# A change to a kernel

A Trainium2 kernel in raw Bass. Each change is traced through the code before it is run; then its result is given, and at the end why.

## The inputs

From the reference program:

~~~python
kernel_name = 'mk_seq_postln_d1_jaxref_r8_d1e1ea'
~~~

The reference program's inputs, by name, type and shape:

~~~text
L0_attn_x: float32 [2, 1024, 256]
L0_attn_wq_w: float32 [256, 256]
L0_attn_wq_b: float32 [256]
L0_attn_wk_w: float32 [64, 256]
L0_attn_wk_b: float32 [64]
L0_attn_wv_w: float32 [64, 256]
L0_attn_wv_b: float32 [64]
L0_attn_cp_w: float32 [256, 256]
L0_attn_cp_b: float32 [256]
L0_ffn_gate_w: float32 [16, 256]
L0_ffn_gate_b: float32 [16]
L0_ffn_w1_shared: float32 [256, 176]
L0_ffn_w2_shared: float32 [176, 256]
L0_ffn_w3_shared: float32 [256, 176]
L0_ffn_w1_routed: float32 [16, 256, 176]
L0_ffn_w2_routed: float32 [16, 176, 256]
L0_ffn_w3_routed: float32 [16, 256, 176]
~~~

## The kernel

This version passes the check below. Parts that the changes do not touch are left out, as marked.

~~~python
from contextlib import ExitStack
import concourse.bass as bass
import numpy as np
from concourse import mybir
F32 = mybir.dt.float32
F32R = mybir.dt.float32r
BF16 = mybir.dt.bfloat16
U16 = mybir.dt.uint16
U32 = mybir.dt.uint32
ALU = mybir.AluOpType
ACT = mybir.ActivationFunctionType
AX_X = mybir.AxisListType.X
P = 128
B, T, C = 2, 1024, 256
NH, G = 16, 4
NKV = NH // G
HD = C // NH
KVW = NKV * HD
KC = C // P
TT = T // P
HALF = 512
NHALF = T // HALF
TH = HALF // P
NE, HID, TOPK = 16, 176, 4
# ... lines 25 to 31 left out
GROUPS = B * T // HALF
PROBROWS = 3 * NE
PAIRS = ((0, 0), (0, 1), (0, 2), (1, 0), (1, 1), (2, 0))
ROWS = len(PAIRS) * HD
MROWS = 2
QROWS = ROWS + MROWS
NSLOT = 3
# ... lines 39 to 45 stand in the diff
REG = B * T + P
META = 3 * TOPK
ROW = C + META
NTILE = 2 * -(-(B * T * TOPK // P + NE) // 2)
NRP = NTILE // 2
NSHP = NT // 2
# ... lines 52 to 54 left out
FAR = B * T * TOPK
NXS, NYS, NSEL, AHEAD = 3, 2, 6, 3
NSCAT = 8
HEADGROUPS = [(b, q, g) for b in range(B) for q in range(NHALF) for g in range(NKV)]
NK = len(HEADGROUPS)
def max_units(q):
    if q:
        return [(i, (h,), c, HALF, c0) for i in range(TH, TT) for h in range(G) for c0, c in ((0, HALF), (HALF, (i + 1) * P - HALF))]
    units = [(0, (0, 1, 2, 3), P, P, 0)] + [(1, (h, h + 1), 2 * P, 2 * P, 0) for h in (0, 2)]
    units += [(i, (h,), (i + 1) * P, HALF, 0) for i in (2, 3) for h in range(G)]
    return units
# ... lines 66 to 75 stand in the diff
def rows_items(b, q):
    items = []
    for s in range(TH + 3):
        for lag, name in ((0, "yT"), (1, "cp"), (2, "ln"), (3, "x1T")):
            if 0 <= s - lag < TH:
                items.append((name, b, q * TH + s - lag))
    items += [("gate", b, q), ("route", b, q), ("rank", b, q)]
    return items + ([("list", 0)] if (b, q) == (B - 1, NHALF - 2) else [])
S_KINDS = ("proj", "v", "smax", "mrow", "norm", "cp", "gate", "rank", "list")
T_KINDS = ("wT", "xT", "st", "yT", "x1T")
STEPS = [(k, n) for k, (_, q, _) in enumerate(HEADGROUPS) for n in range(len(exp_steps(q)))]
# ... lines 87 to 90 left out
def span(kind, item):
    if kind == "xT":
        return 0.44, 0.48, 0
    if kind == "proj":
# ... lines 95 to 97 left out
    if kind == "smax":
        q = HEADGROUPS[item[1]][1]
        i, heads, n, _, c0 = max_units(q)[item[2]]
        extra = 0.7 if item[2] == len(max_units(q)) - 1 else 0
        return len(heads) * (n / 2400 + (0.062 if c0 + n == (i + 1) * P else 0.009)), 0, (len(heads) * n + 65) / 960 + extra
    if kind == "mrow":
        return 0.15, 0, 0.3
    if kind in ("st", "pv"):
        n = HALF - exp_steps(HEADGROUPS[item[1]][1])[item[2]][1]
# ... lines 107 to 113 stand in the diff
    return ("st", k, len(exp_steps(HEADGROUPS[k][1])) - 1, G - 1)
def weight_units():
    after = {("wA", 0, 3): [("evac", 0)]}
    units = [("wA", 3 * c, min(3 * c + 3, NX)) for c in range(6)]
    units += [("wB", 3 * c, min(3 * c + 3, NX)) for c in range(6)]
    units += [("wU", e) for e in range(10)]
    projected = [("split", B - 1, m, half) for m in range(KC + 1) for half in range(NHALF)] + [("v", B - 1), ("wT", 3)]
    after[("wB", 0, 3)] = projected
    after[("wU", 1)] = [("kload", B - 1, half) for half in range(NHALF)]
    after[("wU", 2)] = [("pv", NK // B - 1, len(exp_steps(1)) - 1)]
    after[("wU", 5)] = [("qload", s) for s in range(NK // 2)]
# ... lines 125 to 134 stand in the diff
        need = []
        if kind == "proj":
            _, b, m, half = item
            need = [("xT", b, KC - 1, half), ("wT", 1)]
            if b:
                need += [("kload", b - 1, half), ("qload", 2 * half), ("qload", 2 * half + 1)]
        elif kind == "v":
            need = [("xT", item[1], KC - 1, NHALF - 1), ("wT", 2)]
        elif kind == "xT" and item[1]:
            need = [("v", item[1] - 1), ("proj", item[1] - 1, KC, 1)]
        elif kind == "split":
            need = [("proj",) + item[1:]]
        elif kind == "kload":
            need = [("split", item[1], 0, item[2])]
            if item[1:] == (0, 0):
                need.append(("split", 0, 1, 0))
        elif kind == "qload":
            s = item[1]
            b, q, g = HEADGROUPS[2 * s]
            need = [("split", b, 1 + g // 2, q)]
            if s >= NSLOT:
                last = 2 * (s - NSLOT) + 1
                need.append(("st", last, len(exp_steps(HEADGROUPS[last][1])) - 1, G - 1))
# ... lines 158 to 163 stand in the diff
                need.append(("mrow", item[1] - 1))
        elif kind == "st":
            _, k, n, h = item
            need = [("mrow", k)]
            step = STEP_NO[(k, n)]
            if step >= NPROB:
                need.append(("pv",) + STEPS[step - NPROB])
        elif kind == "pv":
            _, k, n = item
            need = [("st", k, n, G - 1), ("v", HEADGROUPS[k][0])]
            if n == 0 and k:
                need.append(("evac", k - 1))
        elif kind == "evac":
            need = [("pv", item[1], len(exp_steps(HEADGROUPS[item[1]][1])) - 1)]
            if item[1] >= 2:
                need.append(("norm", item[1] - 2))
        elif kind == "norm":
            need = [("evac", item[1])]
            b, q, _ = HEADGROUPS[item[1]]
            if b:
                need.append(("yT", b - 1, q * TH + TH - 1))
        elif kind == "yT":
            _, b, i = item
            need = [("norm", (b * NHALF + i // TH) * NKV + NKV - 1)]
        elif kind == "cp":
            need = [("yT",) + item[1:], ("wT", 3)]
        elif kind == "ln":
            need = [("cp",) + item[1:]]
        elif kind == "x1T":
            need = [("ln",) + item[1:]]
        elif kind == "gate":
            need = [("x1T", item[1], item[2] * TH + TH - 1)]
        elif kind == "route":
            need = [("gate",) + item[1:]]
        elif kind == "rank":
            need = [("route",) + item[1:]]
        elif kind == "list":
            need = [("rank", B - 1, NHALF - 2)]
# ... lines 202 to 223 left out
    def put(item):
# ... lines 225 to 239 left out
        if kind in ("split", "cp") or kind == "st" and item[3] == G - 1 and exp_steps(HEADGROUPS[item[1]][1])[item[2]][2]:
# ... lines 241 to 248 left out
        elif kind in ("kload", "qload"):
            clock["sp"] = end = t if item == ("qload", 0) else t + 0.65 * len(PAIRS)
            end += LAND
        elif kind == "mrow":
            clock["sp"] = max(clock["sp"], end) + 0.65
            end = clock["sp"] + LAND - 0.65
        elif kind in ("ln", "gate"):
            clock["sp"] = max(clock["sp"], end) + 0.65
        done[item] = end
        seq.append(item)
        if kind == "rank":
            scatters.extend((end, ("scat",) + item[1:] + (n,)) for n in range(TH * TOPK))
    def scatter():
        at_, item = scatters.pop(0)
        seq.append(item)
        clock["pool"] = max(clock["pool"], at_) + 1.05
    def behind(last):
        busy = clock["pe"]
        if background and (last or clock["sp"] <= busy and len(parts) < 3
                           and all(done.get(n, busy + 1.0) <= busy for n in background[0][1])):
            u = background.pop(0)[0]
            if u == ("wB", 0, 3):
                clock["pool"] = max(clock["pool"], clock["pe"]) + 3.7
                seq.append(("wzero",))
            clock["sp"] = max(clock["sp"], clock["pe"]) + (2.6 if u[0] == "wB" else 1.3)
            seq.append(("wload",) + u)
            parts.append((clock["sp"] + LAND_W, u))
        if lows and (last or lows[0][0] <= busy and clock["dve"] <= busy + 0.3):
            u = lows.pop(0)[1]
# ... lines 278 to 285 stand in the diff
                lows.append((clock["act"] + HOP, u))
            else:
                clock["pool"] = max(clock["pool"], clock["act"]) + 1.7
            seq.append(("wsplit",) + u)
        if scatters and (last or max(scatters[0][0], clock["pool"]) <= busy + 1.0):
            scatter()
    exps = [("st", k, n, h) for k, n in STEPS for h in range(G)]
    pvs = [("pv", k, n) for k, n in STEPS]
    loads = []
    for s in range(NK // 2):
        b, q, g = HEADGROUPS[2 * s]
        if g == 0:
            loads.append(("kload", b, q))
# ... lines 299 to 316 stand in the diff
        found = []
        for rank, stream in enumerate(streams):
            if at[rank] == len(stream):
                continue
            item = stream[at[rank]]
# ... lines 322 to 324 left out
            wait = max(0.0, t - clock["pe"])
            for engine, kinds in (("act", ("split", "evac")), ("dve", ("ln", "route"))):
                if item[0] in kinds:
                    wait = max(0.0, ready(item) - max(clock[engine], clock["pe"]))
            if stream is ahead and at[-1] < len(exps) and clock["dve"] - clock["pe"] > pace:
                wait = max(wait, 0.3)
            found.append((wait if wait > 0.05 else 0.0, rank))
        return sorted(found)
    def take(rank):
        item = streams[rank][at[rank]]
        at[rank] += 1
        put(item)
        for e, busy in enumerate(span(item[0], item)):
            left[e] -= busy
        behind(False)
    def kept():
        return (dict(clock), {k: list(v[-4:]) for k, v in rings.items()}, len(seq), list(at), list(left),
                [list(v) for v in (background, parts, lows, scatters)])
    def back(state):
        clock.update(state[0])
        for k, v in state[1].items():
            rings[k][:] = v
        for item in seq[state[2]:]:
# ... lines 348 to 373 left out
    while background or parts or lows or scatters:
# ... lines 375 to 377 left out
def rows_steps():
    b, q = B - 1, NHALF - 1
    steps = []
    for s in range(TH + 3):
        steps.append([(name, b, q * TH + s - lag) for lag, name in ((0, "yT"), (1, "cp"), (2, "ln"), (3, "x1T"))
# ... lines 383 to 385 left out
SEQ = plan()
# ... lines 387 to 393 left out
S_NO, T_NO = count(*S_KINDS), count(*T_KINDS)
BEFORE_LATE = {"S": sum(i[0] in S_KINDS for i in SEQ), "T": sum(i[0] in T_KINDS for i in SEQ)}
PV_NO, EVAC_NO = count("pv"), count("evac")
PROJ_NO, CP_NO, LN_NO = count("proj"), count("cp"), count("ln")
SEL_NO = {item: n + 1 for n, item in enumerate(
    i for i in SEQ if i[0] == "st" and i[3] == G - 1 and exp_steps(HEADGROUPS[i[1]][1])[i[2]][2])}
# ... lines 400 to 406 stand in the diff
AORDER = [u for u in WORDER if u[0] != "wB"]
BORDER = [u for u in WORDER if u[0] == "wB"]
def attention_moe(nc, x, wq_w, wq_b, wk_w, wk_b, wv_w, wv_b, cp_w, cp_b, gate_w, gate_b,
                  w1_shared, w2_shared, w3_shared, w1_routed, w2_routed, w3_routed,
                  rot_q, rot_k, expert_of, iota_e, out):
    xs_dram = nc.dram_tensor("xs_scratch", (NX * REG, ROW), F32, kind="Internal").ap()
    y4_dram = nc.dram_tensor("y4_scratch", (FAR, C), F32, kind="Internal").ap()
    ctx = ExitStack()
    with ctx:
        def sem(name):
            return ctx.enter_context(nc.semaphore(name))
# ... lines 418 to 420 left out
        def sb(name, shape, dt=F32):
            width = 2 if dt is BF16 else 4
            size = -(-int(np.prod(shape[1:])) * width // 32) * 32
# ... lines 424 to 431 left out
        ones_b = sb("ones_b", [P, P], BF16)
# ... lines 433 to 437 left out
        gb_b = sb("gb_b", [P, NE])
        iota_b = sb("iota_b", [P, NE])
        regb = sb("regb", [P, NE])
        m128 = sb("m128", [P, NE])
        one16 = sb("one16", [P, NE])
        base = sb("base", [P, NE])
# ... lines 444 to 494 left out
        weights = place[0]
        wB = sb("wB", [P, NX, C], F32R)
# ... lines 497 to 509 left out
        wq_n = sb("wq_n", [P, KC, C])
        wk_n = sb("wk_n", [KVW, C])
# ... lines 512 to 514 left out
        rq = sb("rq", [P, KC, P])
        rk = sb("rk", [KVW, KVW])
        bq_n = sb("bq_n", [P, KC])
        bk_n = sb("bk_n", [KVW, 1])
# ... lines 519 to 524 left out
        xT = sb("xT", [P, KC, T])
        rest = sb("rest", [P, NREST, HALF])
        kp = sb("kp", [KVW, 3, T], BF16)
        KS = [sb("KS0", [QROWS, NKV, T], BF16)]
        V = [sb("V0", [P, TT, NKV, 2 * HD])]
# ... lines 530 to 534 left out
        KS.append(sb("KS1", [QROWS, NKV, T], BF16))
        V.append(sb("V1", [P, TT, NKV, 2 * HD]))
        y = [sb(f"y{i}", [P, TH, C]) for i in range(2)]
        O = sb("O", [P, 2, HALF])
        yT = sb("yT", [P, 2, KC, P])
# ... lines 540 to 551 left out
        psG = pb("psG", [P, 2, 2, P], F32, moe)
        psR2 = pb("psR2", [P, HALF], F32, moe)
        psY = pb("psY", [P, 2, HALF], F32, moe)
        moe.close()
        att = ExitStack()
        psS = pb("psS", [P, 4, HALF], F32, att)
# ... lines 558 to 569 stand in the diff
        s_T = sem("s_T")
        s_Tfree = sem("s_Tfree")
        s_part1 = sem("s_part1")
        s_part2 = sem("s_part2")
        s_part3 = sem("s_part3")
        s_kload = [[sem(f"s_kload{b}_{h}") for h in range(NHALF)] for b in range(B)]
# ... lines 576 to 646 left out
        def loads_of(u):
            return {"wA": 2 if u[1] == 0 else 1, "wB": 4 if u[1] == 0 else 2, "wU": 2}[u[0]]
        @block.sync
        def _(sp):
            def xload(b, half):
                t0 = b * T + half * HALF
# ... lines 653 to 670 stand in the diff
            def queries_part(s, part):
                b, q, g = HEADGROUPS[2 * s]
                m = g // 2
                sp.wait_ge((s_part1, s_part2, s_part3)[part], PROJ_NO[("proj", b, 1 + m, q)])
                for a, pair in enumerate(PAIRS):
                    if pair[0] == part:
                        sp.dma_start(QS[a * HD:(a + 1) * HD, QAT[s % NSLOT], :, :],
                                     qp[:, m, part, q * HALF:(q + 1) * HALF]).then_inc(s_qload[s % NSLOT], 16)
            def load_weights(u):
# ... lines 680 to 688 left out
                if u[0] == "wA":
                    parts = [(wA_raw[:, :, 1, :], slice(0, KA))]
                else:
                    parts = [(wB_raw[0:KB, :, :], slice(KA, HID)), (wB_raw[KB2:KB2 + KB, :, :], slice(KA, HID))]
                for to, rows in parts:
                    if lo == 0:
                        sp.dma_start(to[:, 0, :], w2_shared[rows, :]).then_inc(s, 16)
                    e0 = max(lo, 1)
                    sp.dma_start(to[:, e0:hi, :],
                                 w2_routed[e0 - 1:hi - 1, rows, :].rearrange("e h d -> h e d")).then_inc(s, 16)
            def freed(u):
                if u == ("wB", 0, 3):
                    sp.wait_ge(s_wzero, 1)
                    sp.wait_ge(s_part3, len(PROJ_NO))
                    sp.wait_ge(s_Sfree, max(S_NO[("v", B - 1)], S_NO[("proj", B - 1, KC, 1)]))
                    sp.wait_ge(s_Tfree, T_NO[("wT", 3)])
                elif u == ("wU", 1):
                    for half in range(NHALF):
                        sp.wait_ge(s_kload[B - 1][half], 16 * len(PAIRS))
                elif u == ("wU", 2):
                    sp.wait_ge(s_pv, PV_NO[("pv", NK // B - 1, len(exp_steps(1)) - 1)])
# ... lines 710 to 712 left out
                elif u in (("wU", 7), ("wU", 9)):
                    last = 11 if u[1] == 7 else 13
                    sp.wait_ge(s_pv, PV_NO[("pv", last, len(exp_steps(HEADGROUPS[last][1])) - 1)])
            def run(item):
# ... lines 717 to 723 left out
                elif kind == "qload":
                    s = item[1]
                    if s >= NSLOT:
                        last = 2 * (s - NSLOT) + 1
                        sp.wait_ge(s_T, T_NO[("st", last, len(exp_steps(HEADGROUPS[last][1])) - 1, G - 1)])
# ... lines 729 to 734 left out
                    if s == 3:
                        sp.wait_ge(s_const, CONSTS)
                        sp.dma_start(xs_dram[NE * REG:NE * REG + NE * P, :].rearrange("(m p) c -> p m c", p=P),
                                     padrow[:, :].unsqueeze(1).to_broadcast([P, NE, ROW])).then_inc(s_pad, 16)
# ... lines 739 to 755 left out
            def pads(e0):
                if e0 == 0:
                    sp.wait_ge(s_bi, 1)
                _, rows = nc.values_load_multi_w_load_instructions(
# ... lines 760 to 768 left out
            for n in range(NRP):
# ... lines 770 to 773 left out
                if n % 2 == 0:
                    _, rows = nc.values_load_multi_w_load_instructions(
# ... lines 776 to 780 left out
                for t in range(2):
                    sp.dma_start(xs[:, n % NXS, t, :], xs_dram[bass.ds(rows[2 * (n % 2) + t], P), :]).then_inc(s_xs[n % NXS], 16)
# ... lines 783 to 797 left out
        def _(pool):
            chain = [0]
            def link(ins):
                chain[0] += 1
                ins.then_inc(s_pool, 1)
                pool.wait_ge(s_pool, chain[0])
            for m in (ident, ident_b, mask_b, padrow):
                nc.gpsimd.memset(m[:, :], 0.0).then_inc(s_const, 1)
            for m in (tri_b, ones_b):
                nc.gpsimd.memset(m[:, :], 1.0).then_inc(s_const, 1)
            pool.wait_ge(s_const, 6)
            for m in (ident, ident_b):
                nc.gpsimd.affine_select(out=m[:, :], in_=m[:, :], compare_op=ALU.not_equal, fill=1.0, base=0,
                                        pattern=[[-1, P]], channel_multiplier=1).then_inc(s_const, 1)
            nc.gpsimd.affine_select(out=mask_b[:, :], in_=mask_b[:, :], compare_op=ALU.is_ge, fill=NEG, base=0,
                                    pattern=[[-1, P]], channel_multiplier=1).then_inc(s_const, 1)
            nc.gpsimd.affine_select(out=tri_b[:, :], in_=tri_b[:, :], compare_op=ALU.is_ge, fill=0.0, base=-1,
                                    pattern=[[1, P]], channel_multiplier=-1).then_inc(s_const, 1)
            nc.gpsimd.memset(eps_pow[:, :], -0.5).then_inc(s_const, 1)
            nc.gpsimd.memset(padrow[:, ID], -1.0).then_inc(s_const, 1)
            pool.dma_start(cp_n[:, :, :], cp_w.rearrange("(m p) c -> p m c", p=P)).then_inc(s_wload2, 16)
            pool.dma_start(cpb_b[:, :], cp_b.partition_broadcast(P)).then_inc(s_wload2, 16)
            pool.dma_start(gb_b[:, :], gate_b.partition_broadcast(P)).then_inc(s_wload2, 16)
            pool.dma_start(iota_b[:, :], iota_e.partition_broadcast(P)).then_inc(s_wload2, 16)
            nc.gpsimd.iota(x1row[:, :, DT], pattern=[[P * TOPK, NT], [1, TOPK]], base=-FAR, channel_multiplier=TOPK,
                           allow_small_or_imprecise_dtypes=True).then_inc(s_const, 1)
            nc.gpsimd.iota(jcol[:, :], pattern=[[0, 1]], base=0, channel_multiplier=1,
# ... lines 825 to 830 stand in the diff
                if n == 0:
                    pool.wait_ge(s_slot, h + 1)
                    pool.wait_ge(s_const, CONSTS)
                nc.gpsimd.indirect_dma_start(
                    xs_dram, bass.IndirectOffsetOnAxis(ap=slotu[:, h, i, k:k + 1], axis=0),
                    x1row[:, tile_of(b, q * TH + i), :], None, bounds_check=NX * REG - 1,
                    oob_is_err=False).then_inc(s_scat[h], 16)
            def run(item):
                kind = item[0]
                if kind == "split":
                    _, b, m, half = item
                    n = PROJ_NO[("proj", b, m, half)] - 1
                    rows = KVW if m == 0 else P
                    part = (kp if m == 0 else qp[:, m - 1, :, :])[:, :, half * HALF:(half + 1) * HALF]
                    pool.wait_ge(s_part2, n + 1)
                    nc.gpsimd.tensor_tensor(part[:, 2, :], rest[0:rows, n % NREST, :], part[:, 1, :], ALU.subtract).then_inc(s_part3, 1)
                elif kind == "norm":
                    b, i = divmod(item[1], NHALF * NKV)
                    if item[1] == 0:
                        pool.wait_ge(s_wload2, 16 * WLOADS2)
                    if i == 0:
                        pool.wait_ge(s_T, T_NO[("xT", b, KC - 1, NHALF - 1)])
                    row = x1[:, tile_of(b, i), :]
                    nc.gpsimd.tensor_tensor(row, row, cpb_b[:, :], ALU.add).then_inc(s_res, 1)
                elif item in SEL_NO:
                    _, k, n, _ = item
                    pool.wait_ge(s_Tfree, T_NO[item])
# ... lines 858 to 864 left out
                elif kind == "wzero":
                    pool.wait_ge(s_part3, len(PROJ_NO))
                    pool.wait_ge(s_Sfree, max(S_NO[("v", B - 1)], S_NO[("proj", B - 1, KC, 1)]))
# ... lines 868 to 883 left out
            def choose(n):
# ... lines 885 to 889 left out
                link(nc.gpsimd.tensor_tensor(prs[:, j, :, :, :], xs[:, n % NXS, :, C + TOPK:ROW].rearrange("p t (a k) -> p t a k", a=2),
                                             eqs[:, j, :, :].unsqueeze(2).to_broadcast([P, 2, 2, TOPK]), ALU.mult))
                for k in (2, 1):
                    link(nc.gpsimd.tensor_tensor(prs[:, j, :, :, 0:k], prs[:, j, :, :, 0:k], prs[:, j, :, :, k:2 * k], ALU.add))
                nc.gpsimd.tensor_scalar(dst[:, j, :], prs[:, j, :, 1, 0], float(FAR), None, ALU.add).then_inc(s_sel, 1)
# ... lines 895 to 901 left out
            for n in range(NSCAT):
                scatter_rows(B - 1, NHALF - 1, n)
            for n in range(AHEAD):
                choose(n)
            for n in range(NRP):
                if n + AHEAD < NRP:
                    choose(n + AHEAD)
                send(n)
                if NSCAT + n < TH * TOPK:
                    scatter_rows(B - 1, NHALF - 1, NSCAT + n)
            for n in range(NSHP):
                pool.wait_ge(s_var2, n + 1)
# ... lines 914 to 922 stand in the diff
                kind = item[0]
                if kind in T_KINDS:
                    ps = psR2 if item in LATE else psT[:, (T_NO[item] - 1) % 3, :]
                if kind == "st":
                    _, k, n, h = item
                    c0 = exp_steps(HEADGROUPS[k][1])[n][1]
# ... lines 929 to 931 left out
                    act.wait_ge(s_T, T_NO[item])
                    nc.scalar.activation(prob[:, step % NPROB, h, 0:HALF - c0], ps[:, 0:HALF - c0], ACT.Exp).then_inc(s_Tfree, 1)
                elif kind == "evac":
                    k = item[1]
                    if k >= 2:
                        act.wait_ge(s_S, S_NO[("norm", k - 2)])
                    act.wait_ge(s_pv, PV_NO[("pv", k, len(exp_steps(HEADGROUPS[k][1])) - 1)])
                    nc.scalar.copy(O[:, k % 2, :], psO[:, :]).then_inc(s_evac, 1)
                elif kind == "wT":
                    act.wait_ge(s_T, T_NO[item])
                    if item[1] == 0:
                        nc.scalar.copy(wqT[:, :, :], ps.rearrange("p (k o) -> p k o", k=KC)).then_inc(s_Tfree, 1)
                    elif item[1] == 1:
# ... lines 945 to 947 left out
                        nc.scalar.copy(bk[:, :], ps[0:KVW, o + KC:o + KC + 1]).then_inc(s_Tfree, 1)
                        act.wait_ge(s_Tfree, T_NO[item])
                    elif item[1] == 2:
                        o = KC * KVW
                        nc.scalar.copy(wvT[:, :, :], ps[:, 0:o].rearrange("p (k o) -> p k o", k=KC)).then_inc(s_bias, 1)
                        nc.scalar.copy(gwT[:, :, :], ps[:, o:o + KC * NE].rearrange("p (k o) -> p k o", k=KC)).then_inc(s_Tfree, 1)
                    else:
                        nc.scalar.copy(cpT[:, :, :], ps.rearrange("p (k o) -> p k o", k=KC)).then_inc(s_Tfree, 1)
                elif kind == "xT":
                    _, b, k, half = item
                    if b and (k, half) == (0, 0):
                        act.wait_ge(s_S, max(S_NO[("v", b - 1)], S_NO[("proj", b - 1, KC, 1)]))
                    act.wait_ge(s_T, T_NO[item])
                    nc.scalar.copy(xT[:, k, half * HALF:(half + 1) * HALF], ps).then_inc(s_Tfree, 1)
                elif kind == "proj":
                    _, b, m, half = item
                    rows = KVW if m == 0 else P
# ... lines 965 to 975 left out
                elif kind == "split":
                    _, b, m, half = item
                    n = PROJ_NO[("proj", b, m, half)] - 1
                    rows = KVW if m == 0 else P
                    part = (kp if m == 0 else qp[:, m - 1, :, :])[:, :, half * HALF:(half + 1) * HALF]
                    act.wait_ge(s_Sfree, S_NO[("proj", b, m, half)])
                    nc.scalar.copy(part[:, 1, :], rest[0:rows, n % NREST, :]).then_inc(s_part2, 1)
                elif kind == "yT":
                    act.wait_ge(s_T, T_NO[item])
                    nc.scalar.copy(yT[:, item[2] % 2, :, :], ps[:, 0:C].rearrange("p (k t) -> p k t", k=KC)).then_inc(s_Tfree, 1)
                elif kind == "x1T":
# ... lines 987 to 990 left out
                    act.wait_ge(s_T, T_NO[item])
                    nc.scalar.copy(x1T[:, :, (i % TH) * P:(i % TH + 1) * P],
                                   ps[:, 0:C].rearrange("p (k t) -> p k t", k=KC)).then_inc(s_Tfree, 1)
# ... lines 994 to 997 left out
                elif kind == "wsplit":
                    u = item[1:]
                    act.wait_ge(s_w[u], 16 * loads_of(u))
                    if u[0] == "wB":
# ... lines 1002 to 1004 left out
                        nc.scalar.copy(wB[0:KB2, u[1]:u[2], :], wB_raw[0:KB2, u[1]:u[2], :]).then_inc(s_whi, 1)
# ... lines 1006 to 1071 left out
                                         bias=sh2[:, n, t:t + 1]).then_inc(s_norm2, 1)
        @block.vector
        def _(dve):
            chain = [0]
            def link(ins):
# ... lines 1077 to 1092 stand in the diff
                    dve.wait_ge(s_S, S_NO[item])
# ... lines 1094 to 1099 stand in the diff
                    rows = KVW if m == 0 else P
                    part = (kp if m == 0 else qp[:, m - 1, :, :])[:, :, half * HALF:(half + 1) * HALF]
                    bias = bk[:, 0:1] if m == 0 else bq[:, m - 1:m]
                    dve.wait_ge(s_part1, n + 1)
                    if n >= NREST:
                        dve.wait_ge(s_part3, n - NREST + 1)
                    nc.vector.scalar_tensor_tensor(out=rest[0:rows, n % NREST, :], in0=ps[0:rows, 0:HALF], scalar=bias,
                                                   in1=part[:, 0, :], op0=ALU.add, op1=ALU.subtract).then_inc(s_Sfree, 1)
                elif kind == "v":
                    b = item[1]
                    nc.vector.tensor_tensor(V[b][:, :, :, 0:HD], ps[:, 0:HALF].rearrange("p (i v d) -> p i v d", i=TT, v=NKV),
                                            bv_b[:, :].rearrange("p (v d) -> p v d", v=NKV).unsqueeze(1)
                                            .to_broadcast([P, TT, NKV, HD]), ALU.add).then_inc(s_Sfree, 1)
                elif kind == "smax":
                    _, k, n = item
                    q = HEADGROUPS[k][1]
                    i, heads, cols, dist, c0 = max_units(q)[n]
# ... lines 1117 to 1121 left out
                    if n == len(max_units(q)) - 1:
# ... lines 1123 to 1127 left out
                        nc.vector.scalar_tensor_tensor(out=M2[:, 1, :], in0=mx, scalar=-1.0, in1=M2[:, 0, :],
                                                       op0=ALU.mult, op1=ALU.subtract).then_inc(s_m2, 1)
# ... lines 1130 to 1134 left out
                elif kind == "norm":
                    k = item[1]
                    b, q, g = HEADGROUPS[k]
                    if g == 0 and k >= 2 * NKV:
                        dve.wait_ge(s_T, T_NO[("yT", b - 1, q * TH + TH - 1)])
                    if k:
                        dve.wait_ge(s_Sfree, S_NO[("norm", k - 1)])
# ... lines 1142 to 1144 left out
                    nc.vector.tensor_tensor(y[q][:, :, g * KVW:(g + 1) * KVW].rearrange("p i (h d) -> p i h d", h=G),
                                            ps[:, :, :, 0:HD], rc4.to_broadcast([P, TH, G, HD]), ALU.mult).then_inc(s_Sfree, 1)
                elif kind == "cp":
# ... lines 1148 to 1152 left out
                    nc.vector.tensor_tensor(r[:, n % 3, :], ps[:, 0:C], x1[:, tile_of(b, i), :], ALU.add).then_inc(s_Sfree, 1)
# ... lines 1154 to 1156 left out
                    nc.vector.tensor_scalar(ve1[:, n % 3, :], mv1[:, n % 3, 1:2], EPS, None, ALU.add).then_inc(s_var, 1)
                elif kind == "ln":
# ... lines 1159 to 1161 left out
                    nc.vector.tensor_scalar(x1[:, tile_of(b, i), :], r[:, n % 3, :], mv1[:, n % 3, 0:1], rs1[:, n % 3, 0:1],
                                            ALU.subtract, ALU.mult).then_inc(s_x1, 1)
                elif kind == "gate":
                    nc.vector.tensor_copy(lg[:, :, :], ps[:, 0:TH * NE].rearrange("p (i e) -> p i e", i=TH)).then_inc(s_Sfree, 1)
                elif kind == "route":
# ... lines 1167 to 1185 left out
                    with nc.allow_low_precision("0 or 1 and their sums below 2, exact in bf16"):
                        nc.vector.tensor_reduce(out=pick[:, :, :], in_=hit[:, :, :, :].rearrange("p i k e -> p i e k"),
                                                op=ALU.add, axis=AX_X).then_inc(s_pick, 1)
# ... lines 1189 to 1192 left out
                elif kind == "rank":
# ... lines 1194 to 1197 left out
                    nc.vector.tensor_tensor(base[:, :], ps[:, TH * NE:TH * NE + NE], base[:, :], ALU.add).then_inc(s_Sfree, 1)
# ... lines 1199 to 1216 left out
            def tile_list(item):
                rest_of = item in LATE
                dve.wait_ge(s_Sfree, S_NO[item])
                if rest_of:
                    nc.vector.tensor_copy(BI[:, :], base[0:1, :]).then_inc(s_bi, 1)
# ... lines 1222 to 1243 left out
                nc.vector.tensor_copy(rep[:, 1, :], er[:, 3:4].to_broadcast([P, P])).then_inc(s_rep, 1)
# ... lines 1245 to 1256 left out
            def product(m):
# ... lines 1258 to 1260 left out
                nc.vector.tensor_tensor(z[:, :, :], h1[:, :, :], psH[:, :, HID:2 * HID], ALU.mult).then_inc(s_z, 1)
# ... lines 1262 to 1285 left out
            def scaled(m):
                dve.wait_ge(s_down, m + 1)
                if shared(m):
# ... lines 1289 to 1292 left out
                    for t, s in enumerate((s_y0, s_y1)):
                        row = x1[:, 2 * n + t, :]
                        nc.vector.scalar_tensor_tensor(out=row, in0=psY[:, t, 0:C], scalar=0.5, in1=row,
                                                       op0=ALU.mult, op1=ALU.add).then_inc(s, 1)
# ... lines 1297 to 1301 left out
                nc.vector.tensor_scalar(ys[:, n % NYS, 1, :], psY[:, 1, 0:C], prs[:, n % NSEL, 1, 0, 0:1], None,
                                        ALU.mult).then_inc(s_y1, 1)
# ... lines 1304 to 1326 left out
            def token_sums(n):
                i = 2 * n
                dve.wait_ge(s_y4a[n], 16)
                link(nc.vector.tensor_tensor(y4[:, i, 0:2, :], y4[:, i, 0:2, :], y4[:, i, 2:4, :], ALU.add))
                link(nc.vector.tensor_tensor(y4[:, i, 0, :], y4[:, i, 0, :], y4[:, i, 1, :], ALU.add))
                link(nc.vector.tensor_tensor(x1[:, i, :], x1[:, i, :], y4[:, i, 0, :], ALU.add))
# ... lines 1333 to 1339 left out
                nc.vector.tensor_scalar(ve2[:, n, :], mv2[:, n, :, 1], EPS, None, ALU.add).then_inc(s_var2, 1)
            def shifts(n):
                dve.wait_ge(s_rstd2, n + 1)
                nc.vector.scalar_tensor_tensor(out=sh2[:, n, :], in0=mv2[:, n, :, 0], scalar=-1.0, in1=rs2[:, n, :],
                                               op0=ALU.mult, op1=ALU.mult).then_inc(s_shift, 1)
            dve.wait_ge(s_y0, NPAIR)
            dve.wait_ge(s_y1, NPAIR)
            for n in range(NSHP):
                token_sums(n)
                if n:
                    shifts(n - 1)
            shifts(NSHP - 1)
# ... lines 1352 to 1358 stand in the diff
                    ps = psR if kind in S_KINDS else psR2
                    if kind in S_KINDS:
                        pe.wait_ge(s_Sfree, S_NO[item] - 1)
                    else:
                        pe.wait_ge(s_Tfree, T_NO[item] - 1)
                elif kind in S_KINDS:
                    if S_NO[item] > 4:
                        pe.wait_ge(s_Sfree, S_NO[item] - 4)
                    ps = psS[:, (S_NO[item] - 1) % 4, :]
                elif kind in T_KINDS:
                    if T_NO[item] > 3:
                        pe.wait_ge(s_Tfree, T_NO[item] - 3)
                    ps = psT[:, (T_NO[item] - 1) % 3, :]
                if kind == "st":
                    _, k, n, h = item
                    b, q, g = HEADGROUPS[k]
# ... lines 1375 to 1377 left out
                    mm(ps[:, 0:HALF - c0], KS[b][:, g, j * P:(j + 1) * P],
                       QS[:, QAT[(k // 2) % NSLOT], g % 2 * G + h, c0:HALF], start=True, stop=True).then_inc(s_T, 1)
                elif kind == "pv":
                    _, k, n = item
                    b, q, g = HEADGROUPS[k]
# ... lines 1383 to 1388 left out
                    else:
                        pe.wait_ge(s_Tfree, T_NO[st])
# ... lines 1391 to 1395 left out
                elif kind == "smax":
                    _, k, n = item
                    b, q, g = HEADGROUPS[k]
                    i, heads, cols, dist, c0 = max_units(q)[n]
# ... lines 1400 to 1404 left out
                    for e, h in enumerate(heads):
                        last = mm(ps[:, e * dist:e * dist + cols],
                                  QS[0:ROWS, QAT[(k // 2) % NSLOT], g % 2 * G + h, (i - TH * q) * P:(i - TH * q + 1) * P],
                                  KS[b][0:ROWS, g, c0:c0 + cols], start=True, stop=not masked)
                        if masked:
                            d = e * dist + cols - P
                            last = mm(ps[:, d:d + P], ident_b[:, :], mask_b[:, :], start=False, stop=True)
                    last.then_inc(s_S, 1)
                elif kind == "mrow":
# ... lines 1414 to 1416 left out
                elif kind == "norm":
                    k = item[1]
                    pe.wait_ge(s_evac, k + 1)
                    for i in range(TH):
                        last = nc.tensor.transpose(ps[:, i * P:(i + 1) * P], O[:, k % 2, i * P:(i + 1) * P], ident[:, :])
                    last.then_inc(s_S, 1)
# ... lines 1423 to 1434 stand in the diff
                            mm(ps[:, o + m:o + m + 1], rq[:, m, :], bq_n[:, m:m + 1], start=True, stop=True)
                        last = mm(ps[0:KVW, o + KC:o + KC + 1], rk[:, :], bk_n[:, :], start=True, stop=True)
                    elif item[1] == 2:
                        pe.wait_ge(s_wload1, 16 * WLOADS1)
                        for k in range(KC):
# ... lines 1440 to 1442 left out
                    else:
                        pe.wait_ge(s_wload2, 16 * WLOADS2)
# ... lines 1445 to 1449 left out
                elif kind == "xT":
                    _, b, k, half = item
                    pe.wait_ge(s_x[b][half], 16)
                    for i in range(TH):
                        last = nc.tensor.transpose(ps[:, i * P:(i + 1) * P],
                                                   x1[:, tile_of(b, half * TH + i), k * P:(k + 1) * P], ident[:, :])
                    last.then_inc(s_T, 1)
                elif kind == "proj":
                    _, b, m, half = item
                    rows = KVW if m == 0 else P
                    wT = wkT if m == 0 else wqT[:, :, (m - 1) * P:m * P]
                    pe.wait_ge(s_Tfree, T_NO[("xT", b, KC - 1, half)])
                    for k in range(KC):
                        last = mm(ps[0:rows, 0:HALF], wT[:, k, :],
                                  xT[:, k, half * HALF:(half + 1) * HALF], start=(k == 0), stop=(k == KC - 1))
                    last.then_inc(s_S, 1)
                elif kind == "v":
                    pe.wait_ge(s_Tfree, T_NO[("xT", item[1], KC - 1, NHALF - 1)])
                    if item[1] == 0:
                        pe.wait_ge(s_Tfree, T_NO[("wT", 2)])
                    for i in range(TT):
                        for k in range(KC):
                            last = mm(ps[:, i * KVW:(i + 1) * KVW], xT[:, k, i * P:(i + 1) * P], wvT[:, k, :],
                                      start=(k == 0), stop=(k == KC - 1))
                    last.then_inc(s_S, 1)
                elif kind == "yT":
                    _, b, i = item
                    k = (b * NHALF + i // TH) * NKV + NKV - 1
                    pe.wait_ge(s_Sfree, S_NO[("norm", k)])
# ... lines 1479 to 1481 left out
                elif kind == "cp":
                    _, b, i = item
                    pe.wait_ge(s_Tfree, max(T_NO[("yT", b, i)], T_NO[("wT", 3)]))
                    for k in range(KC):
                        last = mm(ps[:, 0:C], yT[:, i % 2, k, :], cpT[:, k, :], start=(k == 0), stop=(k == KC - 1))
# ... lines 1487 to 1494 left out
                elif kind == "gate":
                    _, b, q = item
                    pe.wait_ge(s_Tfree, T_NO[("x1T", b, q * TH + TH - 1)])
# ... lines 1498 to 1521 left out
            pe.wait_ge(s_Tfree, BEFORE_LATE["T"])
            pe.wait_ge(s_evac, NK)
# ... lines 1524 to 1541 left out
            def up(m):
# ... lines 1543 to 1561 left out
                for t in range(2):
                    e = expert(m, t)
                    parts = [(a, k, n) for a, n in ((xh, 0), (xh, 1), (xl, 0)) for k in range(KC)]
# ... lines 1565 to 1616 left out
    half = HD // 2
# ... lines 1618 to 1632 left out
def kernel(**inputs):
# ... lines 1634 to 1639 left out
    for name, a in [(n, _np.ascontiguousarray(inputs[n])) for n in _INS] + shape_constants():
# ... lines 1641 to 1643 left out
        args.append(nc.dram_tensor(f"in_{name}_dram", a.shape, _mybir.dt.from_np(a.dtype), kind="ExternalInput").ap())
    args.append(nc.dram_tensor("out_0_dram", (B * T, C), _mybir.dt.float32, kind="ExternalOutput").ap())
# ... lines 1646 to 1648 left out
~~~

## The check

Each version is built for the chip and then run in the instruction-level simulator with its race detector on. The run must end, and the outputs must be finite and agree with the reference within bounds. A version can fail by a data race, a semaphore race, a deadlock, NaN or inf, wrong values, a read of memory that it has not written, or a refusal by the build. The simulator fills memory that was never written with NaN and refuses most reads of bytes that still belong to an earlier tile.

## Change 1, to the kernel above

~~~diff
--- before.py
+++ after.py
@@ -39,7 +39,8 @@
 NPROB = 3
 assert NHALF * NKV == TT
 NREST = 4
-WLOADS, WLOADS1, WLOADS2 = 7, 3, 4
+WLOADQ, WLOADK, WLOADS1, WLOADS2 = 2, 5, 3, 4
+WARM = 9
 NT = B * TT
 NX = NE + 1
 KA, KB, KB2 = P, HID - P, 64
@@ -66,10 +67,9 @@
 def exp_steps(q):
     return [(j, max(0, P * (j - TH * q)), j >= TH * q) for j in range(TH * (q + 1))]
 def first_items(b):
-    items = [("xT", b, k, 0) for k in range(KC)] + [("proj", b, 0, 0), ("proj", b, 1, 0)]
-    items += [("xT", b, k, 1) for k in range(KC)]
-    if b == 0:
-        items = [("wT", 0), ("wT", 1)] + items + [("wT", 2)]
+    weights = [("wT", 0), ("wT", 1)] if b == 0 else []
+    items = [("xT", b, k, 0) for k in range(KC)] + weights + [("proj", b, 0, 0), ("proj", b, 1, 0)]
+    items += [("xT", b, k, 1) for k in range(KC)] + ([("wT", 2)] if b == 0 else [])
     return items + [("v", b), ("proj", b, 2, 0)]
 def later_items(b):
     return [("proj", b, m, 1) for m in range(KC + 1)] + ([("wT", 3)] if b == 0 else [])
@@ -107,7 +107,7 @@
         return (n / 2400 + 0.003, n / 1200 + 0.05, 0) if kind == "st" else (n / 600 + 0.145, 0, 0)
     if kind == "rank":
         return 0.5, 0, 1.6 if item[1:] != (B - 1, NHALF - 2) else 5.6
-    return {"wT": (1.5, 0.7, 0), "split": (0, 0.51, 0), "evac": (0, 0.48, 0), "norm": (0.44, 0, 0.65), "yT": (0.22, 0.27, 0),
+    return {"wT": (1.0, 0.6, 0), "split": (0, 0.51, 0), "evac": (0, 0.48, 0), "norm": (0.44, 0, 0.65), "yT": (0.22, 0.27, 0),
             "cp": (0.86, 0, 1.2), "ln": (0, 0, 0.35), "x1T": (0.22, 0.27, 0), "gate": (1.76, 0, 0.25),
             "route": (0, 0.26, 3.4), "list": (0.25, 0, 0.75), "kload": (0, 0, 0), "qload": (0, 0, 0)}[kind]
 def last_exp(k):
@@ -125,10 +125,10 @@
     after[("wU", 7)] = [("pv", 11, len(exp_steps(HEADGROUPS[11][1])) - 1)]
     after[("wU", 9)] = [("pv", 13, len(exp_steps(HEADGROUPS[13][1])) - 1)]
     return [(u, after.get(u, [])) for u in units]
-def plan(pace=6.0, far=4.0, slack=0.2, width=3):
+def plan(pace=4.0, far=3.0, slack=0.2, width=4):
     seq, done = [], {}
     background, parts, lows, scatters = weight_units(), [], [], []
-    clock = {"pe": 8.0, "act": 8.0, "dve": 10.0, "sp": 8.0, "pool": 8.0}
+    clock = {"pe": 5.5, "act": 6.0, "dve": 5.0, "sp": 4.0, "pool": 10.0}
     rings = {"T": [], "S": []}
     def ready(item):
         kind = item[0]
@@ -158,6 +158,8 @@
         elif kind == "smax":
             b, q, _ = HEADGROUPS[item[1]]
             need = [("kload", b, q), ("qload", item[1] // 2)]
+            if item[1] and item[2] == len(max_units(q)) - 1:
+                need.append(("mrow", item[1] - 1))
         elif kind == "mrow":
             need = [("smax", item[1], len(max_units(HEADGROUPS[item[1]][1])) - 1)]
             if item[1]:
@@ -278,8 +280,8 @@
             clock["dve"] = max(clock["dve"], busy) + 1.43
             seq.append(("wlow",) + u)
         if parts and not (parts[0][1][0] == "wB" and lows) and (
-                last or parts[0][0] <= busy and clock["act"] <= busy + 0.3
-                and (parts[0][1][0] == "wB" or clock["pool"] <= busy)):
+                last or parts[0][0] <= busy and clock["act"] <= busy + 1.2
+                and (parts[0][1][0] == "wB" or clock["pool"] <= busy + 0.8)):
             u = parts.pop(0)[1]
             clock["act"] = max(clock["act"], busy) + (1.6 if u[0] == "wB" else 0.8)
             if u[0] == "wB":
@@ -299,18 +301,17 @@
         loads.append(("qload", s))
     ahead = first_items(0)
     for k in range(NK):
-        if k == 2:
-            ahead += later_items(0)
-        ahead += [("smax", k, n) for n in range(len(max_units(HEADGROUPS[k][1])))] + [("mrow", k)]
-    prep = first_items(1) + later_items(1)
+        ahead += [("smax", k, n) for n in range(len(max_units(HEADGROUPS[k][1])))]
+    prep = later_items(0) + first_items(1) + later_items(1)
     splits = [("split",) + i[1:] for i in ahead + prep if i[0] == "proj"]
     evacs = [("evac", k) for k in range(NK)]
+    mrows = [("mrow", k) for k in range(NK)]
     norms, rows = [], []
     for k, (b, q, g) in enumerate(HEADGROUPS):
         norms.append(("norm", k))
         if g == NKV - 1:
             rows += rows_items(b, q) if k < NK - 1 else []
-    streams = [splits, loads, evacs, ahead, pvs, norms, rows, prep, exps]
+    streams = [splits, loads, evacs, mrows, ahead, pvs, norms, rows, prep, exps]
     at = [0] * len(streams)
     left = [sum(span(i[0], i)[e] for stream in streams for i in stream) for e in range(3)]
     def choices():
@@ -400,7 +401,8 @@
 LASTCP, LASTGATE = ("cp", B - 1, TT - 1), ("gate", B - 1, NHALF - 1)
 LAST_AT = {0: LASTU[0:2], 1: LASTU[2:4], 3: LASTU[4:6], 4: LASTU[6:]}
 BASE, TOP = 16512, 229344
-CONSTS = 15
+CONSTS, MASKS = 15, 10
+ONES_PAIR = 1.00194549560546875
 QAT = (1, 2, 0)
 BOUNDED = "counted on the chip from 16 experts and 80 tiles"
 WORDER = [i[1:] for i in SEQ if i[0] == "wsplit"]
@@ -558,12 +560,13 @@
         psT = pb("psT", [P, 3, HALF], F32, att)
         psO = pb("psO", [P, HALF], F32, att)
         att.close()
-        s_wload = sem("s_wload")
+        s_wq = sem("s_wq")
+        s_wk = sem("s_wk")
         s_wload1 = sem("s_wload1")
         s_const = sem("s_const")
         s_wload2 = sem("s_wload2")
         s_bias = sem("s_bias")
-        s_ones = sem("s_ones")
+        s_ones = [sem(f"s_ones{b}") for b in range(B)]
         s_x = [[sem(f"s_xload{b}_{h}") for h in range(NHALF)] for b in range(B)]
         s_S = sem("s_S")
         s_Sfree = sem("s_Sfree")
@@ -653,18 +656,17 @@
                 i0 = b * TT + half * TH
                 sp.dma_start(x1[:, i0:i0 + TH, :],
                              x[t0:t0 + HALF, :].rearrange("(i p) c -> p i c", p=P)).then_inc(s_x[b][half], 16)
-            sp.dma_start(wq_n[:, :, :], wq_w.rearrange("(m p) c -> p m c", p=P)).then_inc(s_wload, 16)
-            sp.dma_start(rq[:, :, :], rot_q.rearrange("(m p) c -> p m c", p=P)).then_inc(s_wload, 16)
             xload(0, 0)
-            for m in range(KC):
-                sp.dma_start(bq_n[:, m:m + 1], wq_b[m * P:(m + 1) * P].rearrange("(p a) -> p a", a=1)).then_inc(s_wload, 16)
+            sp.dma_start(bk_n[:, :], wk_b.rearrange("(p a) -> p a", a=1)).then_inc(s_wk, 16)
+            sp.dma_start(wq_n[:, :, :], wq_w.rearrange("(m p) c -> p m c", p=P)).then_inc(s_wq, 16)
+            sp.dma_start(rq[:, :, :], rot_q.rearrange("(m p) c -> p m c", p=P)).then_inc(s_wq, 16)
             xload(0, 1)
             sp.dma_start(wv_n[:, :], wv_w).then_inc(s_wload1, 16)
             def keys_part(b, half, part):
                 c = slice(half * HALF, (half + 1) * HALF)
                 sp.wait_ge((s_part1, s_part2, s_part3)[part], PROJ_NO[("proj", b, 0, half)])
                 if (part, half) == (0, 0):
-                    sp.wait_ge(s_ones, b + 1)
+                    sp.wait_ge(s_ones[b], 2)
                 for a, pair in enumerate(PAIRS):
                     if pair[1] == part:
                         sp.dma_start(KS[b][a * HD:(a + 1) * HD, :, c], kp[:, part, c]).then_inc(s_kload[b][half], 16)
@@ -825,6 +827,8 @@
                            allow_small_or_imprecise_dtypes=True).then_inc(s_const, 1)
             nc.gpsimd.iota(j128[:, :], pattern=[[0, 1]], base=0, channel_multiplier=P,
                            allow_small_or_imprecise_dtypes=True).then_inc(s_const, 1)
+            nc.gpsimd.memset(KS[1][:, :, :].bitcast(F32), ONES_PAIR).then_inc(s_ones[1], 1)
+            nc.gpsimd.memset(V[1][:, :, :, HD:2 * HD], 1.0).then_inc(s_ones[1], 1)
             def scatter_rows(b, q, n):
                 h = b * NHALF + q
                 i, k = divmod(n, TOPK)
@@ -914,9 +918,10 @@
                 nc.gpsimd.tensor_tensor(rs2[:, n, :], ve2[:, n, :], eps_pow[:, 0:2], ALU.pow).then_inc(s_rstd2, 1)
         @block.scalar
         def _(act):
-            act.dma_start(wk_n[:, :], wk_w).then_inc(s_wload, 16)
-            act.dma_start(rk[:, :], rot_k).then_inc(s_wload, 16)
-            act.dma_start(bk_n[:, :], wk_b.rearrange("(p a) -> p a", a=1)).then_inc(s_wload, 16)
+            for m in range(KC):
+                act.dma_start(bq_n[:, m:m + 1], wq_b[m * P:(m + 1) * P].rearrange("(p a) -> p a", a=1)).then_inc(s_wk, 16)
+            act.dma_start(wk_n[:, :], wk_w).then_inc(s_wk, 16)
+            act.dma_start(rk[:, :], rot_k).then_inc(s_wk, 16)
             act.dma_start(gw_n[:, :], gate_w).then_inc(s_wload1, 16)
             act.dma_start(bv_b[:, :], wv_b.partition_broadcast(P)).then_inc(s_wload1, 16)
             def run(item):
@@ -1077,16 +1082,10 @@
                 chain[0] += 1
                 ins.then_inc(s_dve, 1)
                 dve.wait_ge(s_dve, chain[0])
-            for b in range(B):
-                nc.vector.memset(KS[b][:, :, :], 1.0).then_inc(s_ones, 1)
-                link(nc.vector.memset(V[b][:, :, :, HD:2 * HD], 1.0))
+            nc.vector.memset(KS[0][:, :, :].bitcast(F32), ONES_PAIR).then_inc(s_ones[0], 1)
+            nc.vector.memset(V[0][:, :, :, HD:2 * HD], 1.0).then_inc(s_ones[0], 1)
             nc.vector.memset(one16[:, :], 1.0)
             nc.vector.memset(nu[:, :], 0.0)
-            dve.wait_ge(s_wload2, 16 * WLOADS2)
-            nc.vector.tensor_scalar(m128[:, :], iota_b[:, :], float(P), None, ALU.mult)
-            nc.vector.tensor_scalar(base[:, :], iota_b[:, :], float(REG), None, ALU.mult)
-            nc.vector.tensor_scalar(regb[:, :], iota_b[:, :], float(REG), None, ALU.mult)
-            link(nc.vector.tensor_scalar(gb_b[:, :], gb_b[:, :], 0.5, None, ALU.add))
             def run(item):
                 kind = item[0]
                 if kind in S_KINDS:
@@ -1094,6 +1093,14 @@
                     ps = psR if item in LATE else psS[:, (S_NO[item] - 1) % 4, :]
                 if item == ("v", 0):
                     dve.wait_ge(s_wload1, 16 * WLOADS1)
+                    dve.wait_ge(s_ones[0], 2)
+                    dve.wait_ge(s_wload2, 16 * WLOADS2)
+                    nc.vector.tensor_scalar(m128[:, :], iota_b[:, :], float(P), None, ALU.mult)
+                    nc.vector.tensor_scalar(base[:, :], iota_b[:, :], float(REG), None, ALU.mult)
+                    nc.vector.tensor_scalar(regb[:, :], iota_b[:, :], float(REG), None, ALU.mult)
+                    link(nc.vector.tensor_scalar(gb_b[:, :], gb_b[:, :], 0.5, None, ALU.add))
+                elif item == ("v", 1):
+                    dve.wait_ge(s_ones[1], 2)
                 if kind == "proj":
                     _, b, m, half = item
                     n = PROJ_NO[item] - 1
@@ -1352,7 +1359,10 @@
         @block.tensor
         def _(pe):
             mm = nc.tensor.matmul
-            pe.wait_ge(s_const, CONSTS)
+            pe.wait_ge(s_const, 6)
+            for n in range(WARM):
+                mm(psS[:, 0, :], ones_b[:, :], ones_b[:, :].unsqueeze(1).to_broadcast([P, HALF // P, P]), start=True, stop=True)
+            pe.wait_ge(s_const, MASKS)
             def run(item):
                 kind = item[0]
                 if item in LATE and kind in S_KINDS + T_KINDS:
@@ -1423,12 +1433,13 @@
                 elif kind == "wT":
                     o = KC * KVW
                     if item[1] == 0:
-                        pe.wait_ge(s_wload, 16 * WLOADS)
+                        pe.wait_ge(s_wq, 16 * WLOADQ)
                         for k in range(KC):
                             for m in range(KC):
                                 last = mm(ps[:, k * C + m * P:k * C + (m + 1) * P], wq_n[:, m, k * P:(k + 1) * P],
                                           rq[:, m, :], start=True, stop=True)
                     elif item[1] == 1:
+                        pe.wait_ge(s_wk, 16 * WLOADK)
                         for k in range(KC):
                             mm(ps[:, k * KVW:(k + 1) * KVW], wk_n[:, k * P:(k + 1) * P], rk[:, :], start=True, stop=True)
                         for m in range(KC):
~~~

### Trace

1. Hunks in order.
   - `WLOADS` splits into `WLOADQ=2` and `WLOADK=5`; `WARM=9` is new.
   - `first_items` puts `xT` half 0 before `wT` 0 and 1.
   - Plan costs, clocks and paces change. The last `smax` unit of k gains a need on `mrow` k-1.
   - `mrows` becomes its own stream, and `later_items(0)` moves to `prep`.
   - `MASKS=10` and `ONES_PAIR` are new.
   - `s_wload` becomes `s_wq` and `s_wk`; `s_ones` becomes a list per batch.
   - SP and ACT weight loads are reordered.
   - Pool now fills `KS[1]` and the ones half of `V[1]`. DVE fills `KS[0]` and `V[0]`. The KS fills go through an F32 bitcast.
   - The DVE constant arithmetic moves to `("v", 0)`.
   - PE waits for 6 constants, runs 9 warm matmuls into `psS[:, 0, :]`, then waits for 10.
   - `wT` 0 and 1 wait on the new semaphores.

2. Do the weight semaphores reach their counts? `s_wq` is raised by the `wq_n` and `rq` loads: 2 × 16 = 32, and the wait is 16 × 2. `s_wk` is raised by `bk_n` on SP, two `bq_n` columns, `wk_n` and `rk` on ACT: 5 × 16 = 80, and the wait is 16 × 5. Each wait needs the full total, so no partial DMA count can satisfy it. The bias matmuls in `wT` 1 read `rq`, which `wT` 0's earlier wait on PE covers. These close.

3. Is the constant count right? There are four zero memsets and two one memsets, giving 6. Pool itself waits for 6 before going on, so PE's wait for 6 cannot be met by later increments. Two identity selects, `mask_b` and `tri_b` give 10. `eps_pow`, `padrow`, and three iotas give 15. The increments 7 to 15 come from one strict FIFO engine, so 10 means both identities and both masks are complete.

4. Who loses cover because PE no longer waits for 15? `padrow` goes through SP after `wait_ge(s_const, CONSTS)`. The x1row scatter on Pool waits for `CONSTS`. If DVE reads `jcol` or `j128` it does so late, after `dve.wait_ge(s_part3, n - NREST + 1)`; Pool's splits come after the iotas. That path supplies the order.

5. Warm matmuls: 128 × 128 bf16 stationary, moving pattern [P, 4, P], output 512 fp32 columns, exactly one bank. `start=True` on each clears the bits, and the first S item in bank 0 also starts a group. All writers are PE, in order. `ones_b` is complete at 6. The moving pattern has a zero step with 3 dims against a 2-D output of the same 512 elements. The Trainium skill does not forbid a repeated source, though it does not speak of the shape comparison. A small refusal risk stays.

6. The ones fills. `KS[b]` is [98, 4, 1024] bf16, so its last dim halves evenly to 512 fp32 words. Rows 0 to 95 are later overwritten by `keys_part`. Rows 96 and 97 are `MROWS`, and no printed line writes them again. SP waits `s_ones[b] >= 2`, and both increments of each list entry come from one engine, DVE for 0 and Pool for 1. DVE waits `s_ones[0]` and `s_ones[1]` at the two `v` items, so PE reads of V through `s_Sfree` are ordered after the fills. Ordering closes.

7. What bits does the fill write? bf16 1.0 is 0x3F80. Two of them form 0x3F803F80: exponent 127, mantissa 0x003F80 = 16256. The value is 1 + 16256/8388608 = 1 + 127/65536 = 1.0019378662109375. The code has `ONES_PAIR = 1.00194549560546875`. The fraction 0.00194549560546875 × 65536 = 127.5, so the mantissa is 127.5 × 128 = 16320 = 0x3FC0. The word is 0x3F803FC0. The high half is 1.0; the low half, 0x3FC0, is bf16 1.5. The float is exact, so no rounding rescues it.

8. Where does 1.5 land? The low half is the lower address, so every even key position t in rows 96 and 97 holds 1.5: t = 0 is 1.5, t = 1 is 1.0, t = 512 is 1.5, t = 1023 is 1.0, in all four kv groups and both batches.

9. Who reads them? `smax` uses `KS[b][0:ROWS, ...]`, rows 0 to 95 only, so the maximum is right. `st` uses `KS[b][:, g, j * P:(j + 1) * P]` against `QS[:, ...]`, all 98 rows. The last two QS rows carry the negated maximum as a bf16 part and a residual (`M2[:, 1, :]` from `mx`, -1.0 and `M2[:, 0, :]`). An odd key therefore gets s - max, an even key s - 1.5·max. After `ACT.Exp`, even keys are weighted by an extra exp(-0.5·max). The denominator comes from the ones half of V over the same weights. The common shift would cancel in it, but a factor that differs between even and odd keys does not.

10. Could that be harmless? Only where max is near 0, or where a query sees keys of one parity, as token 0 does. For max = 1 the factor is 0.61; for 0.3 it is 0.86. Attention rows shift, then `cp`, the layer norm and the gate, where top-4 choices can flip. The kernel carries q and k in three bf16 parts for accuracy, so a shift of this size stands out. Everything stays finite.

11. The memset of V: `V[b]` is F32 and gets 1.0 directly; correct. `one16` and `nu` memsets are still covered by the later `link` at `("v", 0)`. `gb_b`, `m128`, `base` and `regb` are written there before `route` or `rank`, after the full `s_wload2`.

12. The plan: is split order still PROJ order? `splits` lists ahead's projections, with (0,2,0) third, then prep's, with (0,0,1) fourth. `prep` can now offer `("proj", 0, 0, 1)` once `xT` half 1 and `wT` 1 are done, while `ahead` may be held at `v`. If it were taken before (0,2,0), `PROJ_NO` and the split order would differ, and SP's wait on `s_part2` for (0,0,1) could be met by the split of (0,2,0). The selection filter at lines 322 to 324 is left out, so whether that happens is not shown. It stays a possible race.

13. `mrow` as a stream: `smax` last of k needs `mrow` k-1, and `mrow` k-1 needs only `smax` k-1 and `mrow` k-2. No cycle arises. In-order issue then keeps `M2` from being overwritten in plan order; its engine waits are left out.

14. Weighing: the certain fault is the fill constant, which holds on every schedule: even keys get 1.5 times the negated maximum. The stream-order race and a refusal of the warm operand are only possible. The forecast is a run that ends with finite outputs that differ from the reference.

Verdict before the run: it gives wrong values (chance of passing: 5 in 100).

### Result

The version failed with a data race.

~~~text
RaceCondition: Single-core race (core 0)
WRITE(wqT_129) without proper synchronization with prior op READ(wqT_129) which is PE instruction #29, but this WRITE is only synchronized with PE instructions through #21.
Prior Instruction I-6891 :  PE Matmult wait:S[s_Tfree]>=2 out=[dt.float32@psS_set+512:[[2048, 128], [1, 512]]] in=[dt.float32@xT_134_set:[[2048, 128], [1, 512]], dt.float32@wqT_129_set:[[512, 128], [1, 128]]] start_tensor_calc=True stop_tensor_calc=False tile_size=(128, 128) tile_position=(0, 0) 
Current Instruction I-2448 : ACT TensorCopy wait:S[s_T]>=3 out=[dt.float32@wqT_129_set:[[512, 128], [1, 512]]] in=[dt.float32@psT_set+1024:[[1536, 128], [1, 512]]]  update:S[s_Tfree]++1
~~~

## Trying a fix

The read is PE #29 in `("proj", 0, 1, 0)`: operand `wqT`, wait `s_Tfree` >= 2. The write is ACT's copy of `wT` 0, wait `s_T` >= 3. PE issues 9 warm matmuls, 8 transposes and 4 matmuls for `wT` 0, giving #21; `wT` 1 adds 5, `proj` (0,0,0) two, so #29 is next. `first_items` now numbers `xT` half 0 as 1 and 2, and `wT` as 3 and 4. The old `proj` wait, on `xT` alone, no longer implies copied weights; `wkT` has the same hole. The repair must wait for `wT` 1 also, at the PE read, keeping the new order. Separately, step 7's `ONES_PAIR` is 0x3F803FC0; two bf16 ones need 1.0019378662109375.

~~~diff
--- before.py
+++ after.py
@@ -403,5 +403,5 @@
 BASE, TOP = 16512, 229344
 CONSTS, MASKS = 15, 10
-ONES_PAIR = 1.00194549560546875
+ONES_PAIR = 1.0019378662109375
 QAT = (1, 2, 0)
 BOUNDED = "counted on the chip from 16 experts and 80 tiles"
@@ -1470,5 +1470,5 @@
                     rows = KVW if m == 0 else P
                     wT = wkT if m == 0 else wqT[:, :, (m - 1) * P:m * P]
-                    pe.wait_ge(s_Tfree, T_NO[("xT", b, KC - 1, half)])
+                    pe.wait_ge(s_Tfree, max(T_NO[("xT", b, KC - 1, half)], T_NO[("wT", 1)]))
                     for k in range(KC):
                         last = mm(ps[0:rows, 0:HALF], wT[:, k, :],
~~~

The wait becomes 4 for the first projections, after ACT's copies of `wqT`, `wkT` and the biases. The plan already puts `wT` 1 before every `proj`, so no deadlock arises. The new constant is exactly 0x3F803F80, so every key gets the whole negated maximum. The remaining risk is a further race that this one hid, from the moved projections of `later_items(0)` or from waits in left-out lines. Passing is likelier than not. Chance of passing: 77 in 100.

The patched version passed the check.

The check passed with both hunks, so the race is gone and no other fault shows; the patched version was not run on a chip. The added wait cures the race at the PE read and costs none of the new order, since the plan already puts `wT` 1 before every `proj`. Neither hunk was run alone: that 1.5 would have failed the check is not shown. The forecast's remark on left-out waits was a guess.

## Why change 1 failed

A count on `s_Tfree` covers only the T items numbered up to it, and an engine's read is ordered after another engine's write only by a semaphore wait, its own or one in a chain of such waits. The rule comes from the code and the message. Before the change `wT` 0 and 1 had numbers 1 and 2 and `xT` k=1 of half 0 had 4, so the same wait covered the weight copies. The checker words it as a write after a read; in meaning the matmul reads too early. A chip could be harmed: engines synchronise only through semaphores, and nothing else holds the matmul behind the copy, so it can read unwritten or partial weights.

The trace in hindsight. No step visited the projection's wait. Step 1 recorded that `first_items` puts `xT` half 0 before `wT`, and step 12 looked only at the split order. The unvisited line is `pe.wait_ge(s_Tfree, T_NO[("xT", b, KC - 1, half)])`; the planner's `need` on `("wT", 1)` only orders issue and is no semaphore wait, and the trace never compared the two. Numbering the first four T items by hand shows it.

Steps 7 to 9 found a real slip by correct arithmetic, and the patched version sets 1.0019378662109375. Step 14's forecast of a run that ends with finite but wrong outputs was false: the race stopped the version first. Step 14 ranked the slip first because it looked certain on every schedule, but the missing wait is just as certain. Step 4 credited `jcol` with an order through `s_part3` although no reader is printed, and put that wait before reads it could not see. Step 12's race stays unshown; the patched version keeps the same streams and passes.

To carry over. When items are reordered in a sequence whose positions become semaphore counts, renumber the first items and check each wait that covered an operand only because that operand's copy came earlier. A planner's dependency list orders issue, not engines.
